# A change to a kernel

A Trainium2 kernel in Tile. Each change is traced through the code before it is run; then its result is given, and at the end why.

## The inputs

From the reference program:

~~~python
kernel_name = 'mk_seq_preln_d4_jaxref_r8_f404c4'
~~~

The reference program's inputs, by name, type and shape:

~~~text
L0_attn_x: float32 [8, 512, 128]
L0_attn_Wq: float32 [128, 128]
L0_attn_gq: float32 [128]
L0_attn_bq: float32 [128]
L0_attn_Wk: float32 [128, 128]
L0_attn_gk: float32 [128]
L0_attn_bk: float32 [128]
L0_attn_Wv: float32 [128, 128]
L0_attn_gv: float32 [128]
L0_attn_bv: float32 [128]
L0_attn_Wp: float32 [128, 128]
L0_attn_bp: float32 [128]
L0_ffn_Wm: float32 [128, 128]
L0_ffn_bm: float32 [128]
L0_ffn_expert_emb: float32 [16, 16]
L0_ffn_W1: float32 [16, 16, 64]
L0_ffn_b1: float32 [16, 64]
L0_ffn_W2: float32 [16, 64, 16]
L0_ffn_b2: float32 [16, 16]
L0_ffn_Wo: float32 [128, 128]
L0_ffn_bo: float32 [128]
L1_attn_w_qkv: float32 [384, 128]
L1_attn_w_out: float32 [128, 128]
L1_ffn_index_b: int32 [256]
L1_ffn_index_t: int32 [256]
L1_ffn_sw1: float32 [64, 128]
L1_ffn_sb1: float32 [64]
L1_ffn_sw2: float32 [64, 128]
L1_ffn_sb2: float32 [64]
L1_ffn_sw3: float32 [128, 64]
L1_ffn_sb3: float32 [128]
L1_ffn_s_ln_g: float32 [64]
L1_ffn_s_ln_b: float32 [64]
L1_ffn_sg_w: float32 [1, 128]
L1_ffn_sg_b: float32 [1]
L1_ffn_eg_w: float32 [8, 128]
L1_ffn_eg_b: float32 [8]
L1_ffn_exp_bias: float32 [8]
L1_ffn_ew1: float32 [8, 64, 128]
L1_ffn_eb1: float32 [8, 64]
L1_ffn_ew2: float32 [8, 64, 128]
L1_ffn_eb2: float32 [8, 64]
L1_ffn_ew3: float32 [8, 128, 64]
L1_ffn_eb3: float32 [8, 128]
L1_ffn_sel_ln_g: float32 [64]
L1_ffn_sel_ln_b: float32 [64]
L2_attn_q_w: float32 [16, 64, 128]
L2_attn_q_b: float32 [16, 1, 64]
L2_attn_k_w: float32 [16, 64, 128]
L2_attn_k_b: float32 [16, 1, 64]
L2_attn_v_w: float32 [16, 64, 128]
L2_attn_v_b: float32 [16, 1, 64]
L2_attn_l_w: float32 [128, 1024]
L2_attn_l_b: float32 [1, 128]
L2_ffn_expert_weights: float32 [1024, 2]
L2_ffn_expert_indices: int32 [1024, 2]
L2_ffn_w1_A: float32 [512, 128]
L2_ffn_w1_B: float32 [512, 512]
L2_ffn_w2_A: float32 [512, 512]
L2_ffn_w2_B: float32 [512, 128]
L3_attn_W1: float32 [128, 128]
L3_attn_W2: float32 [128, 128]
L3_attn_bias: float32 [128]
L3_attn_embeddings_table: float32 [21, 128]
L3_ffn_w_gate: float32 [352, 128]
L3_ffn_w_up: float32 [352, 128]
L3_ffn_w_down: float32 [128, 352]
~~~

## The kernel

This version passes the check below. Parts that the changes do not touch are left out, as marked.

~~~python
from contextlib import ExitStack, contextmanager
import numpy as np
import concourse.bacc as bacc
import concourse.bass as bass
import concourse.tile as tile
from concourse import mybir
from concourse.bass_utils import run_bass_kernel_spmd
F32 = mybir.dt.float32
I32 = mybir.dt.int32
U32 = mybir.dt.uint32
AF = mybir.ActivationFunctionType
ALU = mybir.AluOpType
AX = mybir.AxisListType
P = 128
D = 128
NB = 8
TB = 512
J = TB // P
NT = NB * J
EPS = 1e-5
def _constants():
    p = np.arange(P)
# ... lines 23 to 50 stand in the diff
        "wv": w["L0_attn_Wv"].T,
        "wp": w["L0_attn_Wp"].T,
        "gamma": np.stack([w["L0_attn_gq"], w["L0_attn_gk"], w["L0_attn_gv"]], 1),
        "beta": np.stack([w["L0_attn_bq"], w["L0_attn_bk"], w["L0_attn_bv"]], 1),
    }
    blobs["f0"] = {
        "wm": w["L0_ffn_Wm"],
        "bm": w["L0_ffn_bm"][:, None],
        "emb": np.tile(w["L0_ffn_expert_emb"], (8, 1)),
        "w1": np.tile(w["L0_ffn_W1"].transpose(1, 0, 2).reshape(16, 1024), (8, 1)),
        "b1": np.tile(w["L0_ffn_b1"].T, (2, 1)),
        "w2": np.tile(w["L0_ffn_W2"].transpose(1, 0, 2).reshape(64, 256), (2, 1)),
        "b2": np.tile(w["L0_ffn_b2"], (8, 1)),
        "wo": w["L0_ffn_Wo"],
    }
    pad = np.zeros((64, D), np.float32)
# ... lines 67 to 79 left out
    blobs["a2"] = {
        "q": w["L2_attn_q_w"].reshape(1024, D).T,
        "k": w["L2_attn_k_w"].reshape(1024, D).T,
        "v": w["L2_attn_v_w"].reshape(1024, D).T,
        "qb": w["L2_attn_q_b"].reshape(8, P).T,
        "kb": w["L2_attn_k_b"].reshape(8, P).T,
        "l": _rows(w["L2_attn_l_w"].T),
    }
    blobs["f2"] = {
        "w1a": w["L2_ffn_w1_A"].T,
# ... lines 90 to 102 stand in the diff
    }
    blobs["rows"] = {
        "sb12": np.concatenate([w["L1_ffn_sb1"], w["L1_ffn_sb2"]])[None, :],
        "gates": np.concatenate([w["L1_ffn_eg_b"], w["L1_ffn_sg_b"]])[None, :],
        "eb1": w["L1_ffn_eb1"].reshape(1, 512),
        "eb2": w["L1_ffn_eb2"].reshape(1, 512),
    }
    blobs["bc"] = {
# ... lines 111 to 122 left out
    for blob, parts in blobs.items():
        at, spans[blob] = 0, {}
# ... lines 125 to 129 left out
def body(ctx, tc, dram, spans, x_in, ib, it, ic, ei, out):
    nc = tc.nc
    const = ctx.enter_context(tc.tile_pool(name="const", bufs=1))
    resid = ctx.enter_context(tc.tile_pool(name="resid", bufs=1))
    stat = ctx.enter_context(tc.tile_pool(name="stat", bufs=3))
    norm = ctx.enter_context(tc.tile_pool(name="norm", bufs=2))
    banks = {}
    @contextmanager
    def psum(tags):
        with tc.tile_pool(name="psum", bufs=1, space=bass.MemoryType.PSUM) as pool:
            banks.update(pool=pool, tags=tags)
            yield
    def bank2():
        return banks["pool"].tile([P, 2, TB], F32, tag="two", name="ps2", bufs=banks["tags"]["two"])
    def bank3():
# ... lines 145 to 177 stand in the diff
    half = const.tile([P, 64], F32, tag="half", name="half")
    nc.vector.memset(half, -0.5)
    turn = [0]
    def evacuate(dst, src):
        turn[0] ^= 1
        if turn[0]:
            nc.scalar.copy(dst, src)
        else:
            nc.vector.tensor_copy(dst, src)
    def rstd_(t, var):
        nc.gpsimd.tensor_scalar(t, var, EPS, None, ALU.add)
        nc.gpsimd.tensor_tensor(t, t, half[:, : t.shape[-1]], ALU.pow)
    def normed(b, bias=None):
        s6 = stat.tile([P, J, 6], F32, tag="s6", name="s6")
        mv = stat.tile([P, J, 2], F32, tag="mv", name="mv")
        rs = stat.tile([P, J], F32, tag="rs", name="rs")
# ... lines 194 to 198 left out
        xn = norm.tile([P, J, D], F32, tag="xn", name="xn")
# ... lines 200 to 208 left out
    def ln_block(b, xt=None, bias=None):
        xn = normed(b, bias)
        ps = bank()
        for j in range(J):
            nc.tensor.transpose(ps[:, j * P : (j + 1) * P], xn[:, j, :], ident)
        if xt is None:
            xt = norm.tile([P, TB], F32, tag="xt", name="xt")
        evacuate(xt, ps)
        return xn, xt
    def mm(out_, lhs, rhs, start=True, stop=True):
        nc.tensor.matmul(out_, lhs, rhs, start=start, stop=stop)
    def by_token(terms, bias, width=D, tiles=J):
        ps = bank()
        pv = ps[:, : tiles * width].rearrange("p (j n) -> p j n", j=tiles)
        n = len(terms)
        for j in range(tiles):
            for i, (lhs, rhs) in enumerate(terms):
                last = bias is None and j == tiles - 1 and i == n - 1
                mm(pv[:, j, :], lhs(j), rhs, start=(j == 0 and i == 0), stop=last)
        if bias is not None:
            mm(pv, ones, bias.unsqueeze(1).to_broadcast([1, tiles, width]), start=False, stop=True)
        return pv
    def add_to_residual(b, pv):
        nc.vector.tensor_tensor(x[b], x[b], pv, ALU.add)
    def cols(t, j):
        return t[:, j * P : (j + 1) * P]
    def l0_attn():
        with tc.tile_pool(name="a0", bufs=2) as wp, tc.tile_pool(name="a0h", bufs=1) as hp:
# ... lines 237 to 249 left out
            sc = hp.tile([P, 3], F32, tag="sc", name="sc")
# ... lines 251 to 285 left out
    def l0_ffn():
        with ExitStack() as st:
            once = st.enter_context(tc.tile_pool(name="f0c", bufs=1))
            gp = tc.tile_pool(name="f0g", bufs=2)
            w1 = once.tile([P, 16, 2, 64], F32, tag="w1", name="w1")
            w2 = once.tile([P, 16, 2, 16], F32, tag="w2", name="w2")
# ... lines 292 to 316 left out
            acc = once.tile([P, NB, TB], F32, tag="acc", name="acc")
# ... lines 318 to 322 left out
            def route(b, wp):
# ... lines 324 to 359 left out
                two = bank2()
                for j in range(J):
                    nc.tensor.transpose(cols(two[:, 0, :], j), both_f[:, j, :], ident)
                g = wp.tile([P, TB], F32, tag="g", name="g")
                evacuate(g, two[:, 0, :])
                nc.sync.dma_start(gates[b], g)
                mm(two[:, 1, :], b2_f, g)
                evacuate(acc[:, b, :], two[:, 1, :])
            with psum({"two": 3, "one": 2}), gp as wp:
                for b in range(NB):
                    route(b, wp)
# ... lines 371 to 382 stand in the diff
                hm = wp.tile([P, 4, TB], F32, tag="hm", name="hm", bufs=3)
                p1, p3 = bank("first"), bank3()
                for i in (1, 2, 3, 0):
                    r = slice(32 * i, 32 * (i + 1))
                    mm(
                        p3[:, i - 1, :] if i else p1,
                        w1[r, e, :, :].rearrange("p a i -> p (a i)"),
                        h[r, b, :],
                    )
                bias = f0["b1"][:, e : e + 1]
# ... lines 393 to 395 left out
            def second_half(b, e, hm, gs):
                po = bank()
                for i in range(4):
                    mm(
                        po[32 * i : 32 * (i + 1), :],
                        w2[:, e, :, :].rearrange("p a o -> p (a o)"),
                        hm[:, i, :],
                    )
                pr = wp.tile([P, TB], F32, tag="pr", name="pr")
                nc.vector.tensor_tensor(pr, po, gs, ALU.mult)
                nc.gpsimd.tensor_tensor(acc[:, b, :], acc[:, b, :], pr, ALU.add)
            def finish(b):
                terms = [(lambda j: acc[:, b, j * P : (j + 1) * P], f0["wo"])]
                add_to_residual(b, by_token(terms, None))
            units = [(b, e) for b in range(NB) for e in range(16)]
# ... lines 411 to 419 stand in the diff
                    if n < len(units):
                        hms[n] = first_half(*units[n])
                    if n < 2:
# ... lines 423 to 431 stand in the diff
    def l1_attn():
        with tc.tile_pool(name="a1", bufs=2) as wp:
            def feature_map(dst, src, shape):
                ex = wp.tile(shape, F32, tag=f"ex{len(shape)}", name="ex")
                re = wp.tile(shape, F32, tag=f"re{len(shape)}", name="re")
                nc.scalar.activation(ex, src, AF.Exp)
                nc.scalar.activation(re, src, AF.Relu)
                nc.vector.scalar_tensor_tensor(dst, ex, 1.0, re, ALU.min, ALU.add)
            for b in range(NB):
                _, xt = ln_block(b)
# ... lines 442 to 474 left out
    def l1_ffn():
        with ExitStack() as st:
# ... lines 477 to 495 left out
            def gated(dst, xt, tiles):
                pv = by_token([(lambda j: cols(xt, j), l1["sw12"])], rows["sb12"], tiles=tiles)
                s = wp.tile([P, J, 64], F32, tag="silu", name="silu")
                nc.scalar.activation(s[:, :tiles, :], pv[:, :, :64], AF.Silu)
                nc.vector.tensor_tensor(dst, s[:, :tiles, :], pv[:, :, 64:], ALU.mult)
# ... lines 501 to 516 left out
            one = once.tile([P, 2, 8], F32, tag="one", name="one")
# ... lines 518 to 537 left out
                at = wp.tile([P, 8], U32, tag="at", name="at")
# ... lines 539 to 631 left out
            for b in range(NB):
# ... lines 633 to 643 left out
                pc = by_token([(lambda j, m=m: cols(put[:, m, :], j), val[:, m, :]) for m in range(2)], None)
                for j in range(J):
                    t = b * J + j
                    for src, by in ((pv, rest), (pc, inv)):
                        nc.vector.scalar_tensor_tensor(
                            x[b][:, j, :],
                            src[:, j, :],
                            by[:, t : t + 1],
                            x[b][:, j, :],
# ... lines 653 to 674 stand in the diff
                    pq, pk = bank(), bank()
                    mm(pq, cols(a2["q"], cc), xts[b])
                    mm(pk, cols(a2["k"], cc), xts[b])
                    q = wp.tile([P, TB], F32, tag="q", name="q", bufs=3)
                    k = wp.tile([P, TB], F32, tag="k", name="k", bufs=3)
                    nc.scalar.activation(q, pq, AF.Identity, bias=qb[:, cc : cc + 1], scale=0.125)
# ... lines 681 to 718 stand in the diff
            def context(n):
                ex, sm, vs = exs.pop(n)
                ps = bank("c")
                for kt in range(J):
                    for i in range(2):
# ... lines 724 to 730 stand in the diff
                ct = wp.tile([P, TB], F32, tag="ct", name="ct")
                nc.scalar.copy(ct, ps)
                return ct
            def output(n, ct):
                b, cc = divmod(n, 8)
                if cc == 0:
                    outs[b] = bank("o")
                for j in range(J):
                    mm(
                        cols(outs[b], j),
                        cols(ct, j),
                        cols(a2["l"], cc),
                        start=(cc == 0 and j == 0),
                        stop=(cc == 7 and j == J - 1),
# ... lines 745 to 967 stand in the diff
    arrays["x"] = np.ascontiguousarray(w["L0_attn_x"].reshape(NT * P, D))
    arrays["ib"] = np.ascontiguousarray(w["L1_ffn_index_b"].reshape(1, 256))
    arrays["it"] = np.ascontiguousarray(w["L1_ffn_index_t"].reshape(1, 256))
    by_row = np.stack([w["L1_ffn_index_b"], w["L1_ffn_index_t"]]).reshape(2, 2, P)
    arrays["ic"] = np.ascontiguousarray(by_row.transpose(2, 0, 1))
    arrays["ei"] = np.ascontiguousarray(
        w["L2_ffn_expert_indices"].reshape(8, P, 2).transpose(1, 0, 2)
    )
# ... lines 976 to 988 left out
~~~

## The check

Each version is built for the chip and then run in the instruction-level simulator with its race detector on. The run must end, and the outputs must be finite and agree with the reference within bounds. A version can fail by a data race, a semaphore race, a deadlock, NaN or inf, wrong values, a read of memory that it has not written, or a refusal by the build. The simulator fills memory that was never written with NaN and refuses most reads of bytes that still belong to an earlier tile. Tile gives a tile its slot at its first write; tiles of one tag take their slots in the order in which the code first writes them, while other ready work may be reordered; a deadlock over slots is found when the kernel is built. The race detector takes semaphore waits and drains, with what follows from them, as order. Queue order serves between TensorE's matmuls and transposes, except in the row-tile case below; on another engine it does not order a compute instruction's write after an earlier compute instruction's read, whatever the distance. It also counts as data races, when nothing orders them, two engines on one PSUM bank and 32-partition quadrant, reads included; two matmuls from different row tiles of one tiling mode into one bank and quadrant; and two Pool instructions in which different Q7 cores both read or both write the same 16 partitions, the cores being counted from each operand's start partition. A wait on an engine's compute instruction covers its earlier compute instructions. Most reads of SBUF or PSUM bytes last written under another tensor's name are refused, padding included.

## Change 1, to the kernel above

~~~diff
--- before.py
+++ after.py
@@ -23,28 +23,25 @@
     ident = np.eye(P)
     mask8 = p[:, None] // 8 == p[None, :] // 8
     mask16 = p[:, None] // 16 == p[None, :] // 16
-    expand = np.zeros((P, 4, P))
-    for e in range(8):
-        expand[e, e // 2, (e % 2) * 64 : (e % 2 + 1) * 64] = 1.0
     parts = {
         "ident": ident,
         "mask8": mask8,
         "mask16": mask16,
-        "eq16": p[:, None] % 16 == np.arange(16)[None, :],
         "half16": (p[:, None] // 16) % 2 == np.arange(2)[None, :],
         "half64": p[:, None] // 64 == np.arange(2)[None, :],
         "rank16": np.broadcast_to(16.0 - np.arange(16), (P, 16)),
         "iota512": np.broadcast_to(np.arange(512), (P, 512)),
         "iota8": np.broadcast_to(np.arange(8), (P, 8)),
         "token": np.arange(NT)[None, :] * P + p[:, None],
-        "expand": expand.reshape(P, 4 * P),
     }
     return {k: np.asarray(v, np.float32) for k, v in parts.items()}
 def _rows(a, chunk=P):
     k = a.shape[0] // chunk
     return a.reshape(k, chunk, a.shape[1]).transpose(1, 0, 2).reshape(chunk, k * a.shape[1])
 def _layout(w):
-    blobs = {"c": _constants()}
+    parts = _constants()
+    late = ("ident", "iota8")
+    blobs = {"c": {k: parts.pop(k) for k in late}, "ce": parts}
     blobs["a0"] = {
         "wq": w["L0_attn_Wq"].T,
         "wk": w["L0_attn_Wk"].T,
@@ -90,13 +87,15 @@
         "w1b": _rows(w["L2_ffn_w1_B"]),
         "w2a": _rows(w["L2_ffn_w2_A"].T),
         "w2b": _rows(w["L2_ffn_w2_B"]),
-        "ew": w["L2_ffn_expert_weights"].reshape(8, P, 2).transpose(1, 0, 2).reshape(P, 16),
     }
     pad3 = np.zeros((32, D), np.float32)
     blobs["l3"] = {
         "w1": w["L3_attn_W1"],
         "w2": w["L3_attn_W2"],
         "taps": w["L3_attn_embeddings_table"].T,
+    }
+    blobs["l3w"] = {
+        "ew": w["L2_ffn_expert_weights"].reshape(8, P, 2).transpose(1, 0, 2).reshape(P, 16),
         "gate": _rows(np.concatenate([w["L3_ffn_w_gate"], pad3], 0)),
         "up": _rows(np.concatenate([w["L3_ffn_w_up"], pad3], 0)),
         "down": w["L3_ffn_w_down"],
@@ -145,33 +144,37 @@
         return banks["pool"].tile([P, 3, TB], F32, tag="three", name="ps3", bufs=banks["tags"]["three"])
     def bank(tag="one"):
         return banks["pool"].tile([P, TB], F32, tag=tag, name="ps1", bufs=banks["tags"][tag])
-    def load(blob, engine):
+    early = ExitStack()
+    first = early.enter_context(tc.tile_pool(name="first", bufs=1))
+    def load(blob, engine, pool=const):
         rows, cols = dram[blob].shape
-        t = const.tile([rows, cols], F32, tag=f"blob_{blob}", name=f"blob_{blob}")
+        t = pool.tile([rows, cols], F32, tag=f"blob_{blob}", name=f"blob_{blob}")
         engine.dma_start(t, dram[blob])
         return {k: t[:, lo:hi] for k, (lo, hi) in spans[blob].items()}
     x = [resid.tile([P, J, D], F32, tag=f"x{b}", name=f"x{b}") for b in range(NB)]
     c = load("c", nc.scalar)
+    c.update(load("ce", nc.scalar, first))
     for b in range(NB):
         nc.sync.dma_start(x[b], x_in[b * TB : (b + 1) * TB, :].rearrange("(j p) d -> p j d", p=P))
-    a0 = load("a0", nc.scalar)
-    rows = load("rows", nc.scalar)
+    a0 = load("a0", nc.scalar, first)
+    rows = load("rows", nc.scalar, first)
     n_bc = dram["bc"].shape[1]
     bc_t = const.tile([P, n_bc], F32, tag="blob_bc", name="blob_bc")
     nc.sync.dma_start(bc_t, dram["bc"].partition_broadcast(P))
     bc = {k: bc_t[:, lo:hi] for k, (lo, hi) in spans["bc"].items()}
-    f0 = load("f0", nc.scalar)
-    l1 = load("l1", nc.sync)
-    idx_bc = const.tile([P, 2, 256], I32, tag="idx_bc", name="idx_bc")
-    idx_col = const.tile([P, 2, 2], I32, tag="idx_col", name="idx_col")
+    f0 = load("f0", nc.scalar, first)
+    l1 = load("l1", nc.sync, first)
+    idx_bc = first.tile([P, 2, 256], I32, tag="idx_bc", name="idx_bc")
+    idx_col = first.tile([P, 2, 2], I32, tag="idx_col", name="idx_col")
     for k, src in enumerate((ib, it)):
         nc.sync.dma_start(idx_bc[:, k, :], src.partition_broadcast(P))
     nc.sync.dma_start(idx_col, ic)
-    exp_i = const.tile([P, 8, 2], I32, tag="exp_i", name="exp_i")
+    exp_i = first.tile([P, 8, 2], I32, tag="exp_i", name="exp_i")
     nc.sync.dma_start(exp_i, ei)
+    l3 = load("l3", nc.sync)
+    l3w = load("l3w", nc.sync, first)
+    f2 = load("f2", nc.sync)
     a2 = load("a2", nc.sync)
-    f2 = load("f2", nc.sync)
-    l3 = load("l3", nc.sync)
     ident = c["ident"]
     ones = const.tile([1, P], F32, tag="ones", name="ones")
     nc.vector.memset(ones, 1.0)
@@ -371,12 +374,12 @@
             st.enter_context(psum({"three": 2, "first": 1, "one": 1}))
             wp = st.enter_context(tc.tile_pool(name="f0", bufs=2))
             def spread(b, k):
-                gs = wp.tile([P, 4, TB], F32, tag="gs", name="gs", bufs=4)
-                src = gates[b].rearrange("(h k e) t -> k h e t", h=8, k=4)[k]
+                gs = wp.tile([P, 2, TB], F32, tag="gs", name="gs", bufs=6)
+                src = gates[b].rearrange("(h k e) t -> k h e t", h=8, k=8)[k]
                 for hd in range(8):
                     nc.sync.dma_start(
                         gs[16 * hd : 16 * (hd + 1), :, :],
-                        src[hd].unsqueeze(0).to_broadcast([16, 4, TB]),
+                        src[hd].unsqueeze(0).to_broadcast([16, 2, TB]),
                     )
                 return gs
             def first_half(b, e):
@@ -411,9 +414,9 @@
             with tc.manual_schedule():
                 gs = {}
                 def fetch(n):
-                    if n < 4 * NB:
-                        gs[n] = spread(n // 4, n % 4)
-                for n in range(3):
+                    if n < 8 * NB:
+                        gs[n] = spread(n // 8, n % 8)
+                for n in range(5):
                     fetch(n)
                 hms = {}
                 for n in range(len(units) + 2):
@@ -423,9 +426,9 @@
                         continue
                     k = n - 2
                     b, e = units[k]
-                    if k % 4 == 0:
-                        fetch(k // 4 + 3)
-                    second_half(b, e, hms.pop(k), gs[k // 4][:, e % 4, :])
+                    if k % 2 == 0:
+                        fetch(k // 2 + 5)
+                    second_half(b, e, hms.pop(k), gs[k // 2][:, e % 2, :])
                     if e == 2 and b > 0:
                         finish(b - 1)
                 finish(NB - 1)
@@ -653,22 +656,145 @@
                             ALU.mult,
                             ALU.add,
                         )
-    def l2_attn():
-        with tc.tile_pool(name="a2", bufs=2) as wp:
+    I3 = 352
+    chunks = [(0, P), (1, P), (2, I3 - 2 * P)]
+    def fp4_scale(pool, src, blocks):
+        shape = [P, blocks, 16]
+        s3 = src.rearrange("p (n k) -> p n k", k=16)
+        sc = pool.tile([P, blocks], F32, tag=f"fsc{blocks}", name="fsc")
+        rc = pool.tile([P, blocks], F32, tag=f"frc{blocks}", name="frc")
+        a = pool.tile(shape, F32, tag=f"fa{blocks}", name="fa")
+        nc.vector.tensor_reduce(sc, s3, AX.X, ALU.max, apply_absolute_value=True)
+        nc.vector.tensor_scalar(sc, sc, 1.0 / 6.0, 1e-12, ALU.mult, ALU.max)
+        nc.vector.tensor_scalar(rc, sc, 1.0 + 2.0**-22, None, ALU.mult)
+        nc.vector.reciprocal(rc, rc)
+        nc.vector.tensor_tensor(a, s3, rc.unsqueeze(2).to_broadcast(shape), ALU.mult)
+        return sc, a
+    def fp4_round(pool, dst, sc, a, blocks):
+        shape = [P, blocks, 16]
+        m = pool.tile(shape, F32, tag=f"fm{blocks}", name="fm")
+        nc.vector.tensor_scalar(
+            m.bitcast(I32), a.bitcast(I32), 0x7F800000, None, ALU.bitwise_and
+        )
+        nc.vector.tensor_scalar(m, m, 1.0, 1.5 * 2.0**22, ALU.max, ALU.mult)
+        nc.vector.tensor_tensor(a, a, m, ALU.add)
+        nc.vector.tensor_tensor(a, a, m, ALU.subtract)
+        nc.gpsimd.tensor_tensor(
+            dst.rearrange("p (n k) -> p n k", k=16),
+            a,
+            sc.unsqueeze(2).to_broadcast(shape),
+            ALU.mult,
+        )
+    def late_weights():
+        wt = {}
+        with tc.tile_pool(name="lw", bufs=1) as wp:
+            for name in ("gate", "up"):
+                wq = wp.tile([P, 3 * D], F32, tag="wq", name="wq_" + name)
+                fp4_round(wp, wq, *fp4_scale(wp, l3w[name], 24), 24)
+                ps = bank()
+                for i, n in chunks:
+                    nc.tensor.transpose(ps[:, i * P : i * P + n], cols(wq, i)[:n], ident[:n, :n])
+                wt[name] = const.tile([P, I3], F32, tag="wt_" + name, name="wt_" + name)
+                evacuate(wt[name], ps[:, :I3])
+            wq = wp.tile([P, I3], F32, tag="wq", name="wq_down")
+            fp4_round(wp, wq, *fp4_scale(wp, l3w["down"], 22), 22)
+            ps = bank()
+            for i, n in chunks:
+                nc.tensor.transpose(ps[:n, i * P : (i + 1) * P], wq[:, i * P : i * P + n], ident)
+            wt["down"] = const.tile([P, 3, P], F32, tag="wd", name="wd")
+            evacuate(wt["down"][:, :2, :], ps[:, : 2 * P].rearrange("p (i n) -> p i n", i=2))
+            evacuate(wt["down"][:96, 2, :], ps[:96, 2 * P : 3 * P])
+            ef = wp.tile([P, 8, 2], F32, tag="ef", name="ef")
+            nc.vector.tensor_copy(ef, exp_i)
+            ew = l3w["ew"].rearrange("p (t k) -> p t k", t=8)
+            gk = wp.tile([P, 2, 8, 8], F32, tag="gk", name="gk")
+            for t in range(8):
+                for k in range(2):
+                    nc.vector.tensor_scalar(
+                        gk[:, k, t, :],
+                        c["iota8"],
+                        ef[:, t, k : k + 1],
+                        ew[:, t, k : k + 1],
+                        ALU.is_equal,
+                        ALU.mult,
+                    )
+            gate = wp.tile([P, 8, 8], F32, tag="gate", name="gate")
+            nc.vector.tensor_tensor(gate, gk[:, 0, :, :], gk[:, 1, :, :], ALU.add)
+            gates2 = tc.dram_tile([8, 2, TB], F32, name="gates2")
+            for b in range(2):
+                pg = bank()
+                for j in range(J):
+                    nc.tensor.transpose(pg[:8, j * P : (j + 1) * P], gate[:, b * J + j, :], ident)
+                gt = wp.tile([8, TB], F32, tag="gt", name="gt", bufs=2)
+                evacuate(gt, pg[:8, :])
+                nc.sync.dma_start(gates2[:, b, :], gt)
+        return wt, gates2
+    def late(wt, gates2):
+        with tc.tile_pool(name="a2", bufs=2) as wp, tc.tile_pool(name="l3", bufs=1) as lp:
+            N = NB * 8
             qb = wp.tile([P, 8], F32, tag="qb", name="qb", bufs=1)
-            nc.vector.tensor_scalar(qb, a2["qb"], 0.125, None, ALU.mult)
             xts, vs_, qks, exs, outs = {}, {}, {}, {}, {}
-            N = NB * 8
-            def norm_(b):
-                if b < NB:
-                    _, xts[b] = ln_block(b, bias="lb")
-                    vs_[b] = wp.tile([P, J, 1024], F32, tag="v", name="v")
-            def values(b, u):
-                if b < NB:
-                    j, s = u // 2, slice(u % 2 * TB, (u % 2 + 1) * TB)
+            steps = {}
+            def at(frame, hook, *fs):
+                steps.setdefault((frame, hook), []).extend(fs)
+            def hook(frame, kind):
+                for f in steps.pop((frame, kind), ()):
+                    f()
+            def norm_steps(b, dst, bias=None):
+                t = {}
+                def stats():
+                    s6 = stat.tile([P, J, 6], F32, tag="s6", name="s6")
+                    t["mv"] = mv = stat.tile([P, J, 2], F32, tag="mv", name="mv")
+                    t["rs"] = rs = stat.tile([P, J], F32, tag="rs", name="rs")
+                    for j in range(J):
+                        nc.vector.bn_stats(s6[:, j, :], x[b][:, j, :])
+                    for j in range(J):
+                        nc.vector.bn_aggr(mv[:, j, :], s6[:, j, :])
+                    rstd_(rs, mv[:, :, 1])
+                def scale():
+                    mv, rs = t["mv"], t["rs"]
+                    nb = stat.tile([P, J], F32, tag="nb", name="nb")
+                    t["xn"] = xn = norm.tile([P, J, D], F32, tag="xn", name="xn")
+                    nc.vector.scalar_tensor_tensor(nb, mv[:, :, 0], -1.0, rs, ALU.mult, ALU.mult)
+                    for j in range(J):
+                        nc.scalar.activation(
+                            xn[:, j, :],
+                            x[b][:, j, :],
+                            AF.Identity,
+                            bias=nb[:, j : j + 1],
+                            scale=rs[:, j : j + 1],
+                        )
+                    if bias is not None:
+                        nc.gpsimd.tensor_tensor(
+                            x[b], x[b], bc[bias].unsqueeze(1).to_broadcast([P, J, D]), ALU.add
+                        )
+                def turn_():
                     ps = bank()
-                    mm(ps, cols(xts[b], j), a2["v"][:, s])
-                    nc.vector.tensor_tensor(vs_[b][:, j, s], ps, bc["vb"][:, s], ALU.add)
+                    for j in range(J):
+                        nc.tensor.transpose(cols(ps, j), t["xn"][:, j, :], ident)
+                    nc.scalar.copy(dst(), ps)
+                return stats, scale, turn_, t
+            def new_xt(b):
+                def make():
+                    xts[b] = wp.tile([P, TB], F32, tag="xt", name="xt")
+                    return xts[b]
+                return make
+            def values(n):
+                if n < N:
+                    b, cc = divmod(n, 8)
+                    ps = bank()
+                    pv = ps.rearrange("p (j n) -> p j n", j=J)
+                    for j in range(J):
+                        mm(
+                            pv[:, j, :],
+                            cols(xts[b], j),
+                            cols(a2["v"], cc),
+                            start=(j == 0),
+                            stop=(j == J - 1),
+                        )
+                    vs_[n] = v = wp.tile([P, J, P], F32, tag="v", name="v")
+                    bias = cols(bc["vb"], cc).unsqueeze(1).to_broadcast([P, J, P])
+                    nc.vector.tensor_tensor(v, pv, bias, ALU.add)
             def queries(n):
                 if n < N:
                     b, cc = divmod(n, 8)
@@ -681,38 +807,36 @@
                     nc.vector.tensor_scalar(k, pk, a2["kb"][:, cc : cc + 1], None, ALU.add)
                     qks[n] = q, k
             def scores(n, half):
-                b, cc = divmod(n, 8)
                 q, k = qks[n]
                 if half == 0:
-                    ex = wp.tile([P, 2, J, TB], F32, tag="ex", name="ex")
+                    ex = {}
                     sm = wp.tile([P, J, 2], F32, tag="sm", name="sm")
                     vs = wp.tile([P, J, 2, 64], F32, tag="vs", name="vs")
                     exs[n] = ex, sm, vs
                 ex, sm, vs = exs[n]
-                tiles = slice(2 * half, 2 * half + 2)
                 for kt in (2 * half, 2 * half + 1):
                     ps = bank2()
                     for i in range(2):
                         r = slice(64 * i, 64 * (i + 1))
                         mm(ps[:, i, :], k[r, kt * P : (kt + 1) * P], q[r, :])
+                    ex[kt] = wp.tile([P, 2, TB], F32, tag="ex", name="ex", bufs=7)
                     nm = wp.tile([P, 2], F32, tag="nm", name="nm", bufs=4)
                     nc.vector.tensor_reduce(nm, ps, AX.X, ALU.max, negate=True)
                     for i in range(2):
                         nc.scalar.activation(
-                            ex[:, i, kt, :],
+                            ex[kt][:, i, :],
                             ps[:, i, :],
                             AF.Exp,
                             bias=nm[:, i : i + 1],
                             accum_out=sm[:, kt, i : i + 1],
                         )
             def weigh(n, half):
-                b, cc = divmod(n, 8)
                 ex, sm, vs = exs[n]
                 tiles = slice(2 * half, 2 * half + 2)
                 nc.vector.reciprocal(sm[:, tiles, :], sm[:, tiles, :])
                 nc.gpsimd.tensor_tensor(
                     vs[:, tiles, :, :],
-                    vs_[b][:, tiles, cc * P : (cc + 1) * P].rearrange("p j (i n) -> p j i n", i=2),
+                    vs_[n][:, tiles, :].rearrange("p j (i n) -> p j i n", i=2),
                     sm[:, tiles, :].unsqueeze(3).to_broadcast([P, 2, 2, 64]),
                     ALU.mult,
                 )
@@ -724,7 +848,7 @@
                         mm(
                             ps[64 * i : 64 * (i + 1), :],
                             vs[:, kt, i, :],
-                            ex[:, i, kt, :],
+                            ex[kt][:, i, :],
                             start=(kt == 0),
                             stop=(kt == J - 1),
                         )
@@ -745,223 +869,269 @@
                     )
                 if cc == 7:
                     add_to_residual(b, outs[b].rearrange("p (j d) -> p j d", j=J))
-            with tc.manual_schedule():
-                norm_(0)
-                queries(0)
-                queries(1)
-                for u in range(8):
-                    values(0, u)
-                norm_(1)
-                for n in range(N + 1):
-                    b, cc = divmod(n, 8)
-                    if n < N:
-                        scores(n, 0)
-                    ct = context(n - 1) if n > 0 else None
-                    if n < N:
-                        weigh(n, 0)
-                        scores(n, 1)
-                    queries(n + 2)
-                    if n > 0:
-                        output(n - 1, ct)
-                    if n < N:
-                        values(b + 1, cc)
-                        weigh(n, 1)
-                    if cc == 7:
-                        norm_(b + 2)
-    def l2_ffn():
-        with ExitStack() as st:
-            once = st.enter_context(tc.tile_pool(name="f2c", bufs=1))
-            wp = st.enter_context(tc.tile_pool(name="f2", bufs=2))
-            ef = once.tile([P, 8, 2], F32, tag="ef", name="ef")
-            nc.vector.tensor_copy(ef, exp_i)
-            ew = f2["ew"].rearrange("p (t k) -> p t k", t=8)
-            gk = once.tile([P, 2, 8, 8], F32, tag="gk", name="gk")
-            for t in range(8):
-                for k in range(2):
-                    nc.vector.tensor_scalar(
-                        gk[:, k, t, :],
-                        c["iota8"],
-                        ef[:, t, k : k + 1],
-                        ew[:, t, k : k + 1],
-                        ALU.is_equal,
-                        ALU.mult,
-                    )
-            gate = once.tile([P, 8, 8], F32, tag="gate", name="gate")
-            nc.vector.tensor_tensor(gate, gk[:, 0, :, :], gk[:, 1, :, :], ALU.add)
             w1b = f2["w1b"].rearrange("p (c f) -> p c f", c=4)
             w2a = f2["w2a"].rearrange("p (f e) -> p f e", f=4)
-            for b in range(2):
-                pg = bank()
-                for j in range(J):
-                    nc.tensor.transpose(pg[:8, j * P : (j + 1) * P], gate[:, b * J + j, :], ident)
-                gt = wp.tile([8, TB], F32, tag="gt", name="gt")
-                evacuate(gt, pg[:8, :])
-                _, xt = ln_block(b)
-                cg = wp.tile([P, 4, TB], F32, tag="cg", name="cg")
-                for cc in range(4):
+            ges = {}
+            def fetch(b):
+                ges[b] = lp.tile([P, 4, TB], F32, tag="ge", name="ge")
+                for i in range(2):
+                    nc.sync.dma_start(
+                        ges[b][64 * i : 64 * (i + 1), :, :],
+                        gates2.rearrange("(c i) b t -> i b c t", i=2)[i, b]
+                        .unsqueeze(0)
+                        .to_broadcast([64, 4, TB]),
+                    )
+            def experts(b, xt):
+                cg = lp.tile([P, 4, TB], F32, tag="cg", name="cg")
+                hms, pcs = {}, {}
+                def low(cc):
                     pa = bank()
                     mm(pa, cols(f2["w1a"], cc), xt)
-                    a = wp.tile([P, TB], F32, tag="a", name="a")
-                    evacuate(a, pa)
-                    hm = wp.tile([P, 4, 2, TB], F32, tag="hm", name="hm")
-                    for f in range(4):
+                    a = lp.tile([P, TB], F32, tag="lowa", name="lowa", bufs=2)
+                    nc.vector.tensor_copy(a, pa)
+                    return a
+                def up(cc, a, fs):
+                    for f in fs:
+                        hms[cc, f] = wp.tile([P, 2, TB], F32, tag="ex", name="hm", bufs=7)
                         p1 = bank2()
                         for i in range(2):
                             r = slice(64 * i, 64 * (i + 1))
                             mm(p1[:, i, :], w1b[r, cc, f * P : (f + 1) * P], a[r, :])
-                        nc.scalar.activation(hm[:, f, :, :], p1, AF.Gelu)
-                    pc = bank()
-                    for f in range(4):
+                        nc.scalar.activation(hms[cc, f], p1, AF.Gelu)
+                def down(cc, fs):
+                    if fs[0] == 0:
+                        pcs[cc] = bank("c")
+                    for f in fs:
                         for i in range(2):
                             e = 2 * cc + i
                             mm(
-                                pc[64 * i : 64 * (i + 1), :],
+                                pcs[cc][64 * i : 64 * (i + 1), :],
                                 w2a[:, f, e * 64 : (e + 1) * 64],
-                                hm[:, f, i, :],
+                                hms[cc, f][:, i, :],
                                 start=(f == 0),
                                 stop=(f == 3),
                             )
-                    pe = bank()
-                    mm(pe, cols(c["expand"], cc)[:8], gt)
-                    ge = wp.tile([P, TB], F32, tag="ge", name="ge")
-                    evacuate(ge, pe)
-                    nc.vector.tensor_tensor(cg[:, cc, :], pc, ge, ALU.mult)
-                terms = [(lambda j, i=i: cols(cg[:, i, :], j), cols(f2["w2b"], i)) for i in range(4)]
-                add_to_residual(b, by_token(terms, None))
-    def l3_attn():
-        with tc.tile_pool(name="a3", bufs=2) as wp:
-            pad = 20
-            for b in range(NB):
-                xp = wp.tile([P, pad + TB], F32, tag="xp", name="xp")
-                nc.gpsimd.memset(xp[:, :pad], 0.0)
-                ln_block(b, xp[:, pad:], "b3")
-                acc = wp.tile([P, TB], F32, tag="acc", name="acc")
-                nc.vector.tensor_scalar(
-                    acc, xp[:, pad - 1 : pad - 1 + TB], l3["taps"][:, 1:2], None, ALU.mult
-                )
-                for i in range(2, pad + 1):
-                    nc.vector.scalar_tensor_tensor(
-                        acc,
-                        xp[:, pad - i : pad - i + TB],
-                        l3["taps"][:, i : i + 1],
-                        acc,
-                        ALU.mult,
-                        ALU.add,
-                    )
-                terms = [
-                    (lambda j, xp=xp: xp[:, pad + j * P : pad + (j + 1) * P], l3["w1"]),
-                    (lambda j, acc=acc: cols(acc, j), l3["w2"]),
-                ]
-                add_to_residual(b, by_token(terms, None))
-    def fp4(pool, dst, src, blocks):
-        shape = [P, blocks, 16]
-        s3 = src.rearrange("p (n k) -> p n k", k=16)
-        magic = 1.5 * 2.0**22
-        def whole(tag):
-            return pool.tile(shape, F32, tag=f"{tag}{blocks}", name=tag)
-        sc = pool.tile([P, blocks], F32, tag=f"fsc{blocks}", name="fsc")
-        rc = pool.tile([P, blocks], F32, tag=f"frc{blocks}", name="frc")
-        a, m = whole("fa"), whole("fm")
-        nc.vector.tensor_reduce(sc, s3, AX.X, ALU.max, apply_absolute_value=True)
-        nc.vector.tensor_scalar(sc, sc, 1.0 / 6.0, 1e-12, ALU.mult, ALU.max)
-        nc.vector.tensor_scalar(rc, sc, 1.0 + 2.0**-22, None, ALU.mult)
-        nc.vector.reciprocal(rc, rc)
-        nc.vector.tensor_tensor(a, s3, rc.unsqueeze(2).to_broadcast(shape), ALU.mult)
-        nc.vector.tensor_scalar(
-            m.bitcast(I32), a.bitcast(I32), 0x7F800000, None, ALU.bitwise_and
-        )
-        nc.vector.tensor_scalar(m, m, 1.0, magic, ALU.max, ALU.mult)
-        nc.vector.tensor_tensor(a, a, m, ALU.add)
-        nc.vector.tensor_tensor(a, a, m, ALU.subtract)
-        nc.gpsimd.tensor_tensor(
-            dst.rearrange("p (n k) -> p n k", k=16),
-            a,
-            sc.unsqueeze(2).to_broadcast(shape),
-            ALU.mult,
-        )
-    def l3_ffn():
-        with ExitStack() as st:
-            once = st.enter_context(tc.tile_pool(name="f3c", bufs=1))
-            wp = st.enter_context(tc.tile_pool(name="f3", bufs=1))
-            w3 = st.enter_context(tc.tile_pool(name="f3b", bufs=2))
-            I = 352
-            chunks = [(0, P), (1, P), (2, I - 2 * P)]
-            wt = {}
-            for name in ("gate", "up"):
-                wq = once.tile([P, 3 * D], F32, tag="wq_" + name, name="wq_" + name)
-                fp4(wp, wq, l3[name], 24)
-                ps = bank()
-                for i, n in chunks:
-                    nc.tensor.transpose(ps[:, i * P : i * P + n], cols(wq, i)[:n], ident[:n, :n])
-                wt[name] = once.tile([P, I], F32, tag="wt_" + name, name="wt_" + name)
-                evacuate(wt[name], ps[:, :I])
-            wq = once.tile([P, I], F32, tag="wq_down", name="wq_down")
-            fp4(wp, wq, l3["down"], 22)
-            ps = bank()
-            for i, n in chunks:
-                nc.tensor.transpose(ps[:n, i * P : (i + 1) * P], wq[:, i * P : i * P + n], ident)
-            wd = once.tile([P, 3, P], F32, tag="wd", name="wd")
-            evacuate(wd[:, :2, :], ps[:, : 2 * P].rearrange("p (i n) -> p i n", i=2))
-            evacuate(wd[:96, 2, :], ps[:96, 2 * P : 3 * P])
-            for b in range(NB):
-                xn = normed(b)
-                xq = w3.tile([P, TB], F32, tag="xq", name="xq")
-                fp4(w3, xq, xn.rearrange("p j d -> p (j d)"), 32)
+                    if fs[-1] == 3:
+                        nc.vector.tensor_tensor(cg[:, cc, :], pcs[cc], ges[b][:, cc, :], ALU.mult)
+                a = low(0)
+                for cc in range(5):
+                    nxt = low(cc + 1) if cc < 3 else None
+                    for fs in ((0, 1), (2, 3)):
+                        if cc < 4:
+                            up(cc, a, fs)
+                        if cc > 0:
+                            down(cc - 1, fs)
+                    a = nxt
                 ps = bank()
                 for j in range(J):
-                    nc.tensor.transpose(cols(ps, j), cols(xq, j), ident)
-                xt = norm.tile([P, TB], F32, tag="xt", name="xt")
-                evacuate(xt, ps)
-                h = w3.tile([P, J, I], F32, tag="h", name="h")
-                for j in range(J):
-                    pg = bank2()
-                    mm(pg[:, 0, :I], cols(xt, j), wt["gate"])
-                    mm(pg[:, 1, :I], cols(xt, j), wt["up"])
-                    s = w3.tile([P, I], F32, tag="s", name="s")
-                    nc.scalar.activation(s, pg[:, 0, :I], AF.Silu)
-                    nc.vector.tensor_tensor(h[:, j, :], s, pg[:, 1, :I], ALU.mult)
-                hq = w3.tile([P, J, I], F32, tag="hq", name="hq")
-                for i in range(0, J, 2):
-                    fp4(
-                        w3,
-                        hq[:, i : i + 2, :].rearrange("p j i -> p (j i)"),
-                        h[:, i : i + 2, :].rearrange("p j i -> p (j i)"),
-                        44,
+                    for i in range(4):
+                        mm(
+                            cols(ps, j),
+                            cols(cg[:, i, :], j),
+                            cols(f2["w2b"], i),
+                            start=(j == 0 and i == 0),
+                            stop=(j == J - 1 and i == 3),
+                        )
+                add_to_residual(b, ps.rearrange("p (j d) -> p j d", j=J))
+                if b == 0:
+                    fetch(1)
+            pad = 20
+            def layer3(b, f0_):
+                t = {}
+                def new_xp():
+                    t["xp"] = xp = lp.tile([P, pad + TB], F32, tag="xp", name="xp", bufs=2)
+                    nc.gpsimd.memset(xp[:, :pad], 0.0)
+                    return xp[:, pad:]
+                def tap(i):
+                    return t["xp"][:, pad - i : pad - i + TB], l3["taps"][:, i : i + 1]
+                def conv_v(*taps):
+                    for i in taps:
+                        src, w = tap(i)
+                        if i == 1:
+                            t["acc"] = lp.tile([P, TB], F32, tag="acc", name="acc", bufs=2)
+                            nc.vector.tensor_scalar(t["acc"], src, w, None, ALU.mult)
+                        else:
+                            nc.vector.scalar_tensor_tensor(
+                                t["acc"], src, w, t["acc"], ALU.mult, ALU.add
+                            )
+                def conv_s(*taps):
+                    for i in taps:
+                        src, w = tap(i)
+                        new = "acs" not in t
+                        tag = "acs" if new else "prod"
+                        p = lp.tile([P, TB], F32, tag=tag, name=tag, bufs=2 if new else 3)
+                        nc.scalar.activation(p, src, AF.Copy, scale=w)
+                        if new:
+                            t["acs"] = p
+                        else:
+                            nc.gpsimd.tensor_tensor(t["acs"], t["acs"], p, ALU.add)
+                def join():
+                    nc.vector.tensor_tensor(t["acc"], t["acc"], t["acs"], ALU.add)
+                def conv_out():
+                    ps = bank()
+                    for j in range(J):
+                        for i, (lhs, w) in enumerate(
+                            ((t["xp"][:, pad:], l3["w1"]), (t["acc"], l3["w2"]))
+                        ):
+                            mm(
+                                cols(ps, j),
+                                cols(lhs, j),
+                                w,
+                                start=(j == 0 and i == 0),
+                                stop=(j == J - 1 and i == 1),
+                            )
+                    add_to_residual(b, ps.rearrange("p (j d) -> p j d", j=J))
+                def quant_x1():
+                    src = t2["xn"].rearrange("p j d -> p (j d)")
+                    t["fx"] = fp4_scale(lp, src, 32)
+                def quant_x2():
+                    t["xq"] = t["fx"][1].rearrange("p n k -> p (n k)")
+                    fp4_round(lp, t["xq"], *t["fx"], 32)
+                def turn_x():
+                    ps = bank()
+                    for j in range(J):
+                        nc.tensor.transpose(cols(ps, j), cols(t["xq"], j), ident)
+                    t["xt"] = lp.tile([P, TB], F32, tag="xt3", name="xt3", bufs=2)
+                    nc.scalar.copy(t["xt"], ps)
+                def gated(j):
+                    if j == 0:
+                        t["h"] = lp.tile([P, J, I3], F32, tag="h", name="h")
+                    pg, pu = bank(), bank()
+                    mm(pg[:, :I3], cols(t["xt"], j), wt["gate"])
+                    mm(pu[:, :I3], cols(t["xt"], j), wt["up"])
+                    s = lp.tile([P, I3], F32, tag="s", name="s", bufs=2)
+                    nc.scalar.activation(s, pg[:, :I3], AF.Tanh, scale=0.5)
+                    nc.vector.scalar_tensor_tensor(s, s, 1.0, pg[:, :I3], ALU.add, ALU.mult)
+                    nc.vector.scalar_tensor_tensor(
+                        t["h"][:, j, :], s, 0.5, pu[:, :I3], ALU.mult, ALU.mult
                     )
-                po = bank()
-                ht = w3.tile([P, J, 3, P], F32, tag="ht", name="ht")
-                for j in range(J):
-                    pt = bank()
-                    for i, n in chunks:
-                        nc.tensor.transpose(
-                            pt[:n, i * P : (i + 1) * P], hq[:, j, i * P : i * P + n], ident
+                def part(name, i):
+                    return t[name][:, 2 * i : 2 * i + 2, :].rearrange("p j i -> p (j i)")
+                def quant_h1(i):
+                    t["fh", i] = fp4_scale(lp, part("h", i), 44)
+                def quant_h2(i):
+                    fp4_round(lp, part("h", i), *t["fh", i], 44)
+                def turn_h(i):
+                    if i == 0:
+                        t["ht"] = lp.tile([P, J, 3, P], F32, tag="ht", name="ht")
+                    for j in (2 * i, 2 * i + 1):
+                        pt = bank()
+                        for k, n in chunks:
+                            nc.tensor.transpose(
+                                pt[:n, k * P : (k + 1) * P], t["h"][:, j, k * P : k * P + n], ident
+                            )
+                        nc.scalar.copy(
+                            t["ht"][:, j, :2, :], pt[:, : 2 * P].rearrange("p (i n) -> p i n", i=2)
                         )
-                    evacuate(ht[:, j, :2, :], pt[:, : 2 * P].rearrange("p (i n) -> p i n", i=2))
-                    evacuate(ht[:96, j, 2, :], pt[:96, 2 * P : 3 * P])
-                for j in range(J):
-                    for i, n in chunks:
-                        mm(
-                            cols(po, j),
-                            ht[:n, j, i, :],
-                            wd[:n, i, :],
-                            start=(j == 0 and i == 0),
-                            stop=(j == J - 1 and i == 2),
-                        )
-                add_to_residual(b, po.rearrange("p (j d) -> p j d", j=J))
+                        nc.scalar.copy(t["ht"][:96, j, 2, :], pt[:96, 2 * P : 3 * P])
+                def down():
+                    po = bank()
+                    for j in range(J):
+                        for k, n in chunks:
+                            mm(
+                                cols(po, j),
+                                t["ht"][:n, j, k, :],
+                                wt["down"][:n, k, :],
+                                start=(j == 0 and k == 0),
+                                stop=(j == J - 1 and k == 2),
+                            )
+                    add_to_residual(b, po.rearrange("p (j d) -> p j d", j=J))
+                    nc.sync.dma_start(
+                        out[b * TB : (b + 1) * TB, :].rearrange("(j p) d -> p j d", p=P), x[b]
+                    )
+                stats, scale, turn_, _ = norm_steps(b, new_xp, "b3")
+                stats2, scale2, _, t2 = norm_steps(b, None)
+                plan = [
+                    (0, "E", stats),
+                    (1, "Y", scale),
+                    (1, "E", turn_),
+                    (2, "Y", lambda: (conv_s(11, 12, 13), conv_v(1, 2, 3))),
+                    (2, "E", lambda: (conv_s(14, 15), conv_v(4, 5, 6))),
+                    (3, "Y", lambda: (conv_s(16, 17, 18), conv_v(7, 8))),
+                    (3, "E", lambda: (conv_s(19, 20), conv_v(9, 10))),
+                    (4, "Y", join),
+                    (4, "E", conv_out),
+                    (5, "Y", stats2),
+                    (5, "E", scale2),
+                    (6, "Y", quant_x1),
+                    (7, "Y", quant_x2),
+                    (7, "E", turn_x),
+                    (8, "Y", lambda: gated(0)),
+                    (9, "Y", lambda: gated(1)),
+                    (10, "Y", lambda: gated(2)),
+                    (11, "Y", lambda: gated(3)),
+                    (11, "E", lambda: quant_h1(0)),
+                    (12, "E", lambda: quant_h2(0)),
+                    (13, "E", lambda: quant_h1(1)),
+                    (14, "Y", lambda: turn_h(0)),
+                    (14, "E", lambda: quant_h2(1)),
+                    (15, "Y", lambda: turn_h(1)),
+                    (15, "E", down),
+                ]
+                for frame, kind, f in plan:
+                    at(f0_ + frame, kind, f)
+            for b in range(2, NB):
+                stats, scale, turn_, _ = norm_steps(b, new_xt(b), "lb")
+                at(8 * b - 13, "E", stats)
+                at(8 * b - 12, "Y", scale)
+                at(8 * b - 10, "E", turn_)
+            start = [8 * b + (10, 10, 9, 8)[min(b, 3)] for b in range(NB)]
+            experts_after = {}
+            for b in range(2):
+                made = {}
+                def make(made=made):
+                    made["xt"] = lp.tile([P, TB], F32, tag="xt3", name="xt3", bufs=2)
+                    return made["xt"]
+                stats, scale, turn_, _ = norm_steps(b, make)
+                at(8 * b + 8, "E", stats)
+                at(8 * b + 9, "Y", scale)
+                at(8 * b + 9, "E", turn_)
+                experts_after[8 * b + 9] = (b, made)
+            for b in range(NB):
+                layer3(b, start[b])
+            with tc.manual_schedule():
+                nc.vector.tensor_scalar(qb, a2["qb"], 0.125, None, ALU.mult)
+                fetch(0)
+                for f in norm_steps(0, new_xt(0), "lb")[:3]:
+                    f()
+                queries(0)
+                queries(1)
+                values(0)
+                for f in norm_steps(1, new_xt(1), "lb")[:3]:
+                    f()
+                for n in range(start[-1] + 16):
+                    b, cc = divmod(n, 8)
+                    if n < N:
+                        scores(n, 0)
+                    if 0 < n <= N and n - 1 in exs:
+                        ct = context(n - 1)
+                    if n < N:
+                        weigh(n, 0)
+                    hook(n, "Y")
+                    if n < N:
+                        scores(n, 1)
+                    queries(n + 2)
+                    if 0 < n <= N:
+                        output(n - 1, ct)
+                    values(n + 1)
+                    if n < N:
+                        weigh(n, 1)
+                    hook(n, "E")
+                    if n in experts_after:
+                        ct = context(n)
+                        eb, made = experts_after[n]
+                        experts(eb, made["xt"])
+            assert not steps, steps
     with psum({"two": 2, "one": 4}):
         l0_attn()
+        late_args = late_weights()
     l0_ffn()
     with psum({"two": 2, "one": 4}):
         for step in (l1_attn, l1_ffn):
             step()
+    early.close()
     with psum({"two": 2, "c": 1, "o": 1, "one": 2}):
-        l2_attn()
-    with psum({"two": 2, "one": 4}):
-        for step in (l2_ffn, l3_attn, l3_ffn):
-            step()
-    for b in range(NB):
-        engine = nc.sync if b % 2 else nc.scalar
-        engine.dma_start(out[b * TB : (b + 1) * TB, :].rearrange("(j p) d -> p j d", p=P), x[b])
+        late(*late_args)
 def build(inputs):
     w = {k: np.asarray(v) for k, v in inputs.items()}
     arrays, spans = _joined(_layout(w))
~~~

### Trace

1. Hunks in order.
 - Constants: `expand` and `eq16` go, and the blob splits into `c` and `ce`.
 - `ew`, `gate`, `up` and `down` move to blob `l3w`.
 - `load` takes a pool. `ce`, `a0`, `rows`, `f0`, `l1`, `l3w`, `idx_*` and `exp_i` go to pool `first`.
 - L0 ffn: `gs` becomes [P,2,TB] with 6 buffers.
 - L2 attention, L2 ffn and L3 merge into `late`: per-`cc` `v`, `ex` with bufs=7, hooks "Y"/"E" per frame, pools `a2` and `l3`.
 - `late_weights` runs after `l0_attn`. PSUM for `late` is two 2, c 1, o 1, one 2. Output DMAs move into `down`.

2. Does anything in `late` read a tile of `first` after `early.close()`? Besides `x`, `half` and its own tiles, `late` reads `a2`, `f2`, `l3`, `bc`, `ident`, `wt` and `gates2`. The first five are loaded or viewed in `const`, and `wt[name] = const.tile(...)` keeps the weights there. `exp_i` and `l3w` are read only in `late_weights`, before the close. Whether omitted lines use `eq16` cannot be seen.

3. `gs`: five fetches precede the loop. k=0 issues fetch 5, so 0..5 fill six slots. k=2 issues fetch 6, whose slot belonged to gs[0], read at k=0 and 1. k=126 asks for 68, which `if n < 8 * NB` rejects. Row index is 16h+2k+e, so expert e reads `gs[k // 2][:, e % 2, :]`. The mapping matches.

4. Gates: expert 2c+i sits in partitions 64i.. of `ge`, from `gates2.rearrange("(c i) b t -> i b c t", i=2)[i, b]`. `down` writes expert `2 * cc + i` to `pcs[cc][64*i...]`, the same order. All eight rows are written by two DMAs before the read, a dependency through one DRAM tile.

5. `ex`, 7 slots of 4 KiB. At frame n, `scores(n, 0)` adds 2 to the 4 of n-1, giving 6. `context(n-1)` frees 4 and `scores(n, 1)` adds 2. In `experts`, `context(n)` first frees frame n's four. Then cc=0 writes 4, cc=1 writes 2 (6 live), `down(0,(0,1))` frees 2, and two more make 6. No slot wait depends on a later instruction.

6. Is `ct` right at frame 10? At frame 9, `output(8, ct)` runs, then `ct = context(9)` pops exs[9]. At frame 10 `n - 1 in exs` is false, so `output(9, ct)` takes the kept tile. Frames 17 and 18 behave the same. `weigh(9, 1)` precedes `context(9)`. Bank "c" is copied to `ct` before `pcs[0]` takes it, while "o" stays open in its own bank.

7. `xt`, 2 slots: xts[2] is made in frame 6 "E". `queries(7)` was frame 5 and `values(7)` is frame 6 before the hook, so xts[0] is done. xts[3] is made in 14E, after `values(15)`. `queries(16)` in frame 14 reads xts[2], written at 6. For b=7 the turn is 46E, and `queries(56)` is frame 54. `v`: n+1 is written while n waits for `weigh(n, 1)`, two live.

8. `q` and `k`, 3 slots: n, n+1, n+2. "one", 2 slots: `queries` takes two and `gated` takes pg and pu, each read before the next request. `lowa`: a0 and a1 live, and low(2) comes after both `up(0)` calls.

9. `xn`, 2 slots. Attention norms live 8b-12 Y to 8b-10 E. Layer 3 norms live at start+1 and from start+5 E to start+6 Y, with starts 10, 18, 25, 32, 40, 48, 56, 64. Closest: b=5 at 28Y–30E with layer 3 b=2 at 30E–31Y; b=6 at 36Y–38E with b=3 at 37E–38Y; b=7 at 44Y–46E with b=4 at 45E–46Y. Two at most. `mv` and `rs`, with 3 slots, live a frame each.

10. Single-buffer `h`: start+8 Y to start+15 Y. b=1 ends at 33Y and b=2 begins at 33Y. Do they cross? `layer3(1)` was registered first, so `turn_h(1)` is issued before `gated(0)`. At 40Y b=2 ends before b=3 starts, for the same reason. `xt3`: at 17E expert 1 and then `turn_x` of b=0, two slots; expert 0's tile is finished.

11. Residual order. x[0]: output(7) in frame 8, expert stats 8E, experts end of 9, layer 3 stats 10E. x[1]: 16, 16E, 17, 18E. x[2]: output(23) in frame 24, stats 25E. x[3]: output(31) in 32, before hook 32E. x[7]: frame 64, stats 64E, `down` 79E; the range ends at 80, so `assert not steps` holds.

12. Convolution: taps 1–10 go to `acc` and 11–20 to `acs`, joined in 4Y before `conv_out`. `xp[:, :pad]` is zeroed and the rest copied before any tap. Per-partition scale on an ACTIVATE is allowed by the Trainium skill's ScalarE page; whether the builder takes it with `AF.Copy` is not printed.

13. Gating: (tanh(g/2)+1)·g·0.5·u equals silu(g)·u. Each VectorE instruction has one PSUM input, within the limit of the Trainium skill's PSUM page. The fp4 result now overwrites `h` or `a` in place, after `fp4_scale` read its source. Rounding arithmetic is unchanged, but tanh and the new sum order may tip a few fp4 steps.

14. PSUM groups: `values`, `conv_out` and the experts' sum start only at the first matmul of the bank, and later column blocks find cleared bits and overwrite. `down` starts per 64-partition half, in separate quadrants. Row tiles in `scores` and `up` write separate banks of `bank2`. Partitions 96–127 of chunk 2 of `ht` and `wd` are unwritten and unread, through `[:n]`.

15. Space in `late`, roughly: `a2` pool 56 KiB (ex 28, q and k 12, xt, v, vs and ct 16). `l3` pool 67 KiB (ge and cg 16, prod 6, ht 6, h 5.5, others). Residents about 73 KiB with x 16, f2 20, a2 16, norm 8, wt 4. That is near 196 of about 208 KiB; `bc` is partly unseen, so the total cannot be closed. L0 ffn loses 8 KiB of `gs` and gains 4 KiB of `wt`.

16. Weighing: no race, slot cycle or stale read appeared. The riskiest access is `h` with one buffer at frame 33, closed by the registration order of `layer3(b, start[b])`. Remaining risks are space, the `AF.Copy` scale and fp4 tipping. The forecast is a pass.

Verdict before the run: it passes the check (chance of passing: 79 in 100).

### Result

The version passed the check. It also gave the right result on a Trainium2 chip.

## Why change 1 passed

A near version deadlocked:

~~~text
DeadlockException: Deadlock detected!
Tile ge_6878 (needed by I-6879, InstDMACopy from kernel.py::878) is waiting for a slot of tag 'ge' (without tag= or offset=, a tile's tag is its name) of pool 'l3' (bufs=1); all of that tag's slots are held by ge_5918.
Tile hm_6747 (needed by I-6751, InstActivation from kernel.py::900) is waiting for a slot of tag 'ex' of pool 'a2' (bufs=7); all of that tag's slots are held by ex_6645, ex_6653, ex_6681, ex_6689, hm_6732, hm_6737, hm_6742.
Tile ps2_6762 (needed by I-6763, InstMatmult from kernel.py::222) is waiting for a slot of tag 'two' of pool 'psum' (bufs=2); all of that tag's slots are held by ps2_6748, ps2_6757.
[cut]
~~~

From that version to this one:

~~~diff
--- before.py
+++ after.py
@@ -1076,5 +1076,5 @@
                 at(8 * b - 12, "Y", scale)
                 at(8 * b - 10, "E", turn_)
-            start = [8 * b + (10 if b < 2 else 8) for b in range(NB)]
+            start = [8 * b + (10, 10, 9, 8)[min(b, 3)] for b in range(NB)]
             experts_after = {}
             for b in range(2):
@@ -1104,5 +1104,6 @@
                     if n < N:
                         scores(n, 0)
-                    ct = context(n - 1) if 0 < n <= N else None
+                    if 0 < n <= N and n - 1 in exs:
+                        ct = context(n - 1)
                     if n < N:
                         weigh(n, 0)
@@ -1111,5 +1112,5 @@
                         scores(n, 1)
                     queries(n + 2)
-                    if ct is not None:
+                    if 0 < n <= N:
                         output(n - 1, ct)
                     values(n + 1)
@@ -1118,4 +1119,5 @@
                     hook(n, "E")
                     if n in experts_after:
+                        ct = context(n)
                         eb, made = experts_after[n]
                         experts(eb, made["xt"])
~~~

The tightest place is tag `ex` (`bufs=7`), which attention and `experts` share. After `scores(9, 1)`, frame 9 holds four `ex` tiles, and `up(0, ...)` asks for four `hm` tiles before any `down` frees one: 4 + 4 = 8 > 7.

The passing version runs `ct = context(n)` before `experts(eb, made["xt"])`, which reads and frees the four. The experts then peak at six. The guard `n - 1 in exs` keeps that `ct` for `output(n - 1, ct)` one frame later.

The near version left `context(9)` to frame 10. Its message shows exactly this: an `hm` tile waits for tag `ex`, held by four `ex_` and three `hm_` tiles. The waits on `ge` and on tag `two` likely follow from it. The rule is that under a manual schedule, when the waiting write can get no other slot, a slot whose readers are held in their engine's order behind that write, or behind work that waits for it, never frees.

The changed `start` likely closes a second cycle. With start 24 for block 2, `gated(0)` falls in frame 32 while block 1's `turn_h(1)` comes in frame 33, and `h` has one slot. With 25 both fall in frame 33, block 1 first. The shown message does not name `h`; that change alone was not run.

The trace in hindsight. The forecast was right. Step 5 decided it: `context(n)` frees four `ex` slots first, and the recount gives six live at both peaks. Step 6 holds for the carried `ct` at frames 10 and 18, and step 10 for `h` at frames 33 and 40. Recounted slots, frames and bytes agree. Step 16 ranks `h` as riskiest; the near run's printed message shows the `ex` pressure instead, which step 5 had closed. The result settles the doubts left open in step 2 (unseen uses of `eq16`), step 12 (`AF.Copy` with a per-partition scale), step 13 (tipped fp4 steps) and step 15 (a space total with `bc` partly unseen).

To carry over. When two interleaved stages share a tag under a manual schedule, add the tiles still held by the first stage to the most the second writes before its first release, and check that the releasing reads are issued before that write. For a single-buffer tile of staggered blocks, compare the last-read frame with the next block's first-write frame, and the order within the frame.
